# Node and edge features through graph-network layers with normalisation and feed-forward blocks

A Trainium2 kernel in raw Bass, and a series of changes to it. Each change is traced through the code, then its result is given.

The kernel walks 50000 nodes in 98 groups of 512 rows and 12800 padded edges in 25 groups, first in the five-stage software pipeline of `run_pipeline` and then in shorter passes built by `passes` and `node_passes`. SP moves tables between DRAM and SBUF, and Pool gathers and scatters rows and computes inverse roots with `ALU.pow`. The tensor engine multiplies and transposes into PSUM, ACT applies activations and row scalings, and DVE does the statistics, normalisations and sums. Order between engines, and most order that matters within one, comes from hand-placed semaphores, most of whose counts follow the group number. First and last groups are peeled as straight code with integer counts, while the middle runs in `Fori` loops whose counts are computed from a register.

## The inputs

The reference program's inputs, by name, type and shape:

~~~text
x: float32 [50000, 128]
src: int32 [12500]
dst: int32 [12500]
edge_attr_128: float32 [12500, 128]
edge_type_8: int32 [12500]
edge_weight: float32 [12500]
L0_gnn_g1: float32 [128]
L0_gnn_b1: float32 [128]
L0_gnn_g2: float32 [128]
L0_gnn_b2: float32 [128]
L0_gnn_eps_gin: float32 []
L0_gnn_Wg1: float32 [128, 128]
L0_gnn_bg1: float32 [128]
L0_gnn_Wg2: float32 [128, 128]
L0_gnn_bg2: float32 [128]
L0_gnn_Wf1: float32 [128, 512]
L0_gnn_bf1: float32 [512]
L0_gnn_Wf2: float32 [512, 128]
L0_gnn_bf2: float32 [128]
L1_gnn_eps: float32 [1]
L2_gnn_eps: float32 []
L2_gnn_W1: float32 [128, 128]
L2_gnn_b1: float32 [128]
L2_gnn_gamma: float32 [128]
L2_gnn_beta: float32 [128]
L2_gnn_W2: float32 [128, 128]
L2_gnn_b2: float32 [128]
L3_gnn_Wq: float32 [128, 128]
L3_gnn_bq: float32 [128]
L3_gnn_Wk: float32 [128, 128]
L3_gnn_bk: float32 [128]
L3_gnn_Wv: float32 [128, 128]
L3_gnn_bv: float32 [128]
L3_gnn_Wskip: float32 [128, 128]
L3_gnn_bskip: float32 [128]
~~~

## The kernel

This version passes the check below. Parts that the changes do not touch are left out, as marked.

~~~python
from contextlib import ExitStack
import concourse.bass as bass
from concourse import mybir
F32 = mybir.dt.float32
I32 = mybir.dt.int32
U8 = mybir.dt.uint8
ALU = mybir.AluOpType
ACT = mybir.ActivationFunctionType
P = 128
N = 50000
E = 12500
D = 128
DF = 4 * D
R = 4
G = P * R
NG = -(-N // G)
LAST = N - G
SEEN = (NG - 1) * G - LAST
EG = 25
EP = EG * G
ET = EG * R
FAR = 65536
LN_EPS = 1e-5
BN_EPS = 1e-5
SM_SCALE = float(D) ** -0.5
BIG = 1e30
MAP_P = 80
PC = 5
KC = 20
KW = EP // KC
PIPE = NG + EG
MAP_PUT, MAP_GET, PRE_GOT = 2, 12, 24
MAP_PAIRS = ET // PC // 2
# ... lines 34 to 39 left out
def node_row(q):
    if isinstance(q.i, int) and q.g == NG - 1:
        return LAST
    return q.g * G
def build(nc, a):
    ctx = ExitStack()
    with ctx:
        def sb(name, shape, dt=F32):
            return ctx.enter_context(nc.sbuf_tensor(name, shape, dt))
        def pb(name, shape=(P, G)):
            return ctx.enter_context(nc.psum_tensor(name, list(shape), F32))
        def sem(name):
            return ctx.enter_context(nc.semaphore(name))
        def pair(name):
            return [sem(name + "0"), sem(name + "1")]
        def f(t):
            return t.rearrange("p r d -> p (r d)")
        xA = nc.dram_tensor("table_a", (N + EP, D), F32).ap()
        Y = nc.dram_tensor("table_y", (N + G, D), F32).ap()
        xB = nc.dram_tensor("table_b", (N, D), F32).ap()
        xC = nc.dram_tensor("table_c", (N + EP, D), F32).ap()
        xC_edges = nc.dram_tensor("table_c_edges", (EP, D), F32).ap()
        newest = nc.dram_tensor("newest", (N, 1), I32).ap()
        dst_tab = nc.dram_tensor("dst_sorted", (EP + 2,), I32).ap()
        src_tab = nc.dram_tensor("src_sorted", (EP,), I32).ap()
        perm_tab = nc.dram_tensor("edge_order", (EP,), I32).ap()
# ... lines 66 to 75 left out
        COLS = ["g1", "b1", "g2", "b2", "bg1", "L2b1", "gamma", "beta", "bq", "bk", "bv"]
# ... lines 77 to 100 left out
        X = sb("X", [P, ET, D])
        H = sb("H", [P, ET, D])
        HT = H[:].rearrange("p t d -> p (t d)")
# ... lines 104 to 142 left out
        def rows4(ap):
            return ap.rearrange("(p r) d -> p r d", r=R)
        def store_rows(sp, table, q, buf):
            if isinstance(q.i, int) and q.g == NG - 1:
                return sp.dma_start(rows4(table[LAST + SEEN:N, :]), buf[SEEN // R:P])
            return sp.dma_start(rows4(table[span(q.g * G, G), :]), buf)
        def edge4(ap):
            return ap.rearrange("(r p) d -> p r d", p=P)
        def span(start, size):
            return slice(start, start + size) if isinstance(start, int) else bass.ds(start, size)
        def ge(eng, s, v):
            if not (isinstance(v, int) and v <= 0):
                eng.wait_ge(s, v)
        def after_wait(eng):
            eng.sem_inc(waited, 1)
        def bcast(t):
            return t[:].unsqueeze(1).to_broadcast([P, R, D])
# ... lines 160 to 181 left out
            for c, k in enumerate(("L0_gnn_eps_gin", "L1_gnn_eps", "L2_gnn_eps")):
                yield eps3[:, c:c + 1], a[k].partition_broadcast(P)
        CONST = 16 * len(list(const_dmas()))
        POOL_CONST, ROWS_READY, SETUP_DVE = 15, 17, 25
        BN_COV, BN_QUAD, BN_VAR, BN_DONE = 5, 7, 11, 1
        def run_pipeline(fori, step):
            def peeled(first, end):
                for s in range(first, end):
                    at_stage = [Group((s - lag) // 2, (s - lag) % 2, "N" if s - lag < NG else "E")
                                if 0 <= s - lag < PIPE else None for lag in range(5)]
                    step(s // 2, s % 2, *at_stage)
            def looped(first, end, kind, work=None):
                if work is not None or kind == "E":
                    for k in range(2):
                        step(first, k, *(Group(first + (k - lag) // 2, (k - lag) % 2, kind) for lag in range(5)),
                             work=work)
                    first += 1
                with fori(first, end) as i:
                    for k in range(2):
                        step(i, k, *(Group(i + (k - lag) // 2, (k - lag) % 2, kind) for lag in range(5)),
                             work=work)
            peeled(0, 2 * MAP_PUT)
            looped(MAP_PUT, MAP_GET, "N", "put")
            looped(MAP_GET, MAP_GET + MAP_PAIRS, "N", "get")
            looped(MAP_GET + MAP_PAIRS, PRE_GOT, "N")
            looped(PRE_GOT, NG // 2 - 1, "N", "pre")
            for s in (NG - 2, NG - 1):
                step(s // 2, s % 2, *(Group((s - lag) // 2, (s - lag) % 2, "N") for lag in range(5)), work="pre")
            peeled(NG, NG + 4)
            looped((NG + 4) // 2, (PIPE - 1) // 2, "E")
            peeled(PIPE - 1, PIPE + 4)
        def passes(fori, kind, lags, step):
            count = NG if kind == "N" else EG
            def peeled(first, end):
                for s in range(first, end):
                    step(*(Group((s - lag) // 2, (s - lag) % 2, kind) if 0 <= s - lag < count else None
                           for lag in range(lags + 1)))
            first, last = (lags + 1) // 2 + 1, (count - 1) // 2
            peeled(0, 2 * first)
            with fori(first, last) as i:
                for k in range(2):
                    step(*(Group(i + (k - lag) // 2, (k - lag) % 2, kind) for lag in range(lags + 1)))
            peeled(2 * last, count + lags)
        def edge_groups(fori, step):
            passes(fori, "E", 1, step)
        def node_passes(fori, step):
            def peeled(first, end):
                for s in range(first, end):
                    step(*(Group((s - lag) // 2, (s - lag) % 2, "N") if 0 <= s - lag < NG else None
                           for lag in range(5)))
            def looped(first, last, own):
                with fori(first, last) as i:
                    for k in range(2):
                        qs = [Group(i + (k - lag) // 2, (k - lag) % 2, "N") for lag in range(5)]
                        qs[0].own = own
                        step(*qs)
            peeled(0, 6)
            looped(3, EG, True)
            looped(EG, NG // 2 - 1, False)
            peeled(NG - 2, NG + 4)
        def own_pair(p):
            return p.i < EG if isinstance(p.i, int) else p.own
        def tile(ap, q, r):
            return ap[:, span(q * R + r, 1), :].rearrange("p o d -> p (o d)")
        x_loaded = pair("x_loaded")
        attr_got = pair("attr_got")
        var = {n: sem("var_" + n) for n in "123s"}
        nma_made, nmb_made = sem("nma_made"), sem("nmb_made")
        powc, pow2, pow3 = sem("powc"), sem("pow2"), sem("pow3")
        xb_made, xc_made, s_made = sem("xb_made"), sem("xc_made"), sem("s_made")
# ... lines 252 to 273 left out
            def __getitem__(self, name):
                return self.where[name][0]
            def at(self, name, n):
                _, k, total = self.where[name]
                return total * (n - 1) + k if total > 1 else n
# ... lines 279 to 294 left out
        PAIRS_N = NG // 2
        block = ctx.enter_context(nc.Block())
        @block.sync
        def _(sp):
# ... lines 299 to 318 left out
            def load(q):
# ... lines 320 to 322 left out
                sp.dma_start(xin[:, q.b], rows4(a["x"][span(node_row(q), G), :])).then_inc(x_loaded[q.b], 16)
            def step(i, k, fr, mi, ba, ta, od, work=None):
                if fr is not None and fr.kind == "N" and not (isinstance(fr.i, int) and fr.g == NG - 1):
                    load(Group(fr.i + (fr.b + 1) // 2, 1 - fr.b, "N"))
                if ta is not None:
                    sp.wait_ge(xA_made, ta.n)
                    if ta.kind == "N":
                        store_rows(sp, xA, ta, oA[:, ta.b]).then_inc(xA_stored[ta.b], 16)
                        sp.wait_ge(y_made, ta.n)
                        store_rows(sp, Y, ta, oB[:, ta.b]).then_inc(y_stored[ta.b], 16)
                    else:
                        sp.dma_start(edge4(xA[span(N + ta.j * G, G), :]), X[:, span(ta.j * R, R), :]).then_inc(xAe_stored[ta.b], 16)
                if work == "get":
                    c = 2 * (i - MAP_GET) + k
                    sp.wait_ge(map_got[k], 32 * PC * (i - MAP_GET + 1))
                    sp.dma_start(news_i[:, span(c * PC, PC)], newr[:, k, 0:PC]).then_inc(new_kept[k], 16)
                    sp.dma_start(newd_i[:, span(c * PC, PC)], newr[:, k, 8:8 + PC]).then_inc(new_kept[k], 16)
                if work == "pre":
                    sp.wait_ge(pre_got[k], 16 * R * (i - PRE_GOT + 1))
                    after_wait(sp)
                    sp.dma_start((X if k else H)[:, span((i - PRE_GOT) * R, R), :], gr[:, k]).then_inc(pre_kept[k], 16)
            load(Group(0, 0, "N"))
            run_pipeline(nc.sync.Fori, step)
            sp.wait_ge(ts_done, EG)
            for b in range(2):
                sp.wait_ge(map_put[b], 16 * PC * MAP_PAIRS)
            for g in range(NG):
                row = LAST if g == NG - 1 else g * G
# ... lines 351 to 356 left out
            for b in range(2):
                sp.wait_ge(l1_added[b], 16 * R * ((EG + 1 - b) // 2))
            def nb_load(p):
                ge(sp, nb["x"], nb.at("x", p.n - 2))
                after_wait(sp)
                sp.dma_start(xin[:, p.b], rows4(Y[span(node_row(p), G), :])).then_inc(nb_loaded[p.b], 16)
            def nb_step(p, before):
                if p is not None and not (isinstance(p.i, int) and p.g == NG - 1):
                    nb_load(Group(p.i + (p.b + 1) // 2, 1 - p.b, "N"))
                if before is not None:
                    sp.wait_ge(nb["x"], nb.at("x", before.n))
                    store_rows(sp, xB, before, oA[:, before.b]).then_inc(nb_stored[before.b], 16)
            nb_load(Group(0, 0, "N"))
            passes(nc.sync.Fori, "N", 1, nb_step)
            def q2_store(q, _):
                if q is not None:
                    sp.wait_ge(q2["x"], q2.at("x", q.n))
                    sp.dma_start(edge4(xC[span(N + q.g * G, G), :]), X[:, span(q.g * R, R), :]).then_inc(q2_stored[q.b], 16)
                    sp.dma_start(edge4(xC_edges[span(q.g * G, G), :]), X[:, span(q.g * R, R), :]).then_inc(q2_stored[q.b], 16)
            edge_groups(nc.sync.Fori, q2_store)
            def n2_load(p):
                ge(sp, n2["ta"], n2.at("ta", p.n - 2))
                after_wait(sp)
                ge(sp, n2["x2"], n2.at("x2", p.n - 2))
                after_wait(sp)
                sp.dma_start(xin[:, p.b], rows4(xB[span(node_row(p), G), :])).then_inc(n2_loaded[p.b], 16)
            def n2_step(p, mi, ba, ta, la):
                if p is not None and not (isinstance(p.i, int) and p.g == NG - 1):
                    n2_load(Group(p.i + (p.b + 1) // 2, 1 - p.b, "N"))
                if ba is not None:
                    sp.wait_ge(n2["xc"], n2.at("xc", ba.n))
                    store_rows(sp, xC, ba, oA[:, ba.b]).then_inc(n2_cst[ba.b], 16)
                if la is not None:
                    sp.wait_ge(n2["o"], n2.at("o", la.n))
                    store_rows(sp, a["out"], la, s2b[:, la.b]).then_inc(n2_ost[la.b], 16)
                if p is not None and p.b == 0 and own_pair(p):
                    sp.wait_ge(own_got, 16 * R * (p.i + 1))
                    after_wait(sp)
                    sp.dma_start(X[:, span(p.i * R, R), :], gr[:, 0]).then_inc(own_kept, 16)
            n2_load(Group(0, 0, "N"))
            node_passes(nc.sync.Fori, n2_step)
            for b in range(2):
                sp.wait_ge(n2_ost[b], 16 * PAIRS_N)
                sp.wait_ge(l3_put[b], 16 * R * ((EG + 1 - b) // 2))
        @block.gpsimd
        def _(pool):
            POOL = nc.gpsimd
# ... lines 404 to 421 left out
            pool.wait_ge(const_loaded, CONST)
            pool.wait_ge(setup_dve, SETUP_DVE)
            def inverse_root(out, in_):
                return POOL.tensor_tensor(out, in_, mhalf[:, 0:in_.shape[-1]], ALU.pow)
            def gather(dst, table, index, s):
                POOL.indirect_dma_start(dst, None, table, bass.IndirectOffsetOnAxis(ap=index, axis=0)).then_inc(s, 16)
            def indices(ring, lst, t, count, s, n):
                POOL.tensor_copy(ring[:, 0:count], lst[:, span(t, count)]).then_inc(s, 1)
                pool.wait_ge(s, n)
                after_wait(pool)
            def attr_gather(j, i, b):
                ge(pool, ta_done, j - 1)
                indices(ixr[:, b], perm_i, j * R, R, ix_attr, j + 1)
                for r in range(R):
                    gather(at[:, b, r, :], a["edge_attr_128"], ixr[:, b, r:r + 1], attr_got[b])
            def step(i, k, fr, mi, ba, ta, od, work=None):
                if fr is not None:
                    pool.wait_ge(var["1"], 3 * fr.n)
                    if fr.kind == "E":
                        pool.wait_ge(var["s"], 3 * (fr.j + 1))
                        ge(pool, xhs_made, fr.j)
                    ge(pool, xh1_made, fr.n - 1)
                    inverse_root(ro[:, 0:8 if fr.kind == "E" else 4], vinc[:, 0:8 if fr.kind == "E" else 4]).then_inc(powc, 1)
                if work == "put":
                    c = 2 * (i - MAP_PUT) + k
                    ge(pool, map_put[k], 16 * PC * (i - MAP_PUT))
                    indices(ixr[:, k], skip_or_dst, c * PC, PC, ix_put, 2 * c + 1)
                    indices(ixs[:, k], pos_i, c * PC, PC, ix_put, 2 * c + 2)
                    for t in range(PC):
                        POOL.indirect_dma_start(newest, bass.IndirectOffsetOnAxis(ap=ixr[:, k, t:t + 1], axis=0),
                                                ixs[:, k, t:t + 1], None, bounds_check=N - 1,
                                                oob_is_err=False).then_inc(map_put[k], 16)
                if work == "get":
                    c = 2 * (i - MAP_GET) + k
                    for b in range(2):
                        pool.wait_ge(map_put[b], 16 * PC * MAP_PAIRS)
                    ge(pool, new_kept[k], 32 * (i - MAP_GET))
                    indices(ixr[:, k], src_i, c * PC, PC, ix_got, 2 * c + 1)
# ... lines 460 to 474 left out
                if mi is not None:
                    pool.wait_ge(var["2"], 3 * mi.n)
                    ge(pool, xh2_made, mi.n - 1)
                    inverse_root(r2[:], vin2[:]).then_inc(pow2, 1)
                if ta is not None and ta.kind == "E":
                    for b in range(2):
# ... lines 481 to 489 left out
                if ba is not None:
                    pool.wait_ge(var["3"], 3 * ba.n)
                    ge(pool, xA_made, ba.n - 2)
                    ge(pool, y_made, ba.n - 2)
                    inverse_root(r3[:, ba.b], vin3[:]).then_inc(pow3, 1)
            run_pipeline(POOL.Fori, step)
            pool.wait_ge(xhs_made, EG)
# ... lines 497 to 501 left out
            for b in range(2):
                pool.wait_ge(xA_stored[b], 16 * PAIRS_N)
                pool.wait_ge(xAe_stored[b], 16 * ((EG + 1 - b) // 2))
                pool.wait_ge(new_kept[b], 32 * MAP_PAIRS)
                pool.wait_ge(y_put[b], 16 * R * ((EG + 1 - b) // 2))
            def l1_step(q, before):
                if q is not None:
# ... lines 509 to 522 left out
            def nb_step(p, before):
                if p is not None:
                    pool.wait_ge(nb["var"], 3 * p.n)
                    ge(pool, nb["x"], nb.at("x", p.n - 2))
                    inverse_root(r3[:, p.b], vin_nb[p.b][:]).then_inc(nb["pw"], 1)
            passes(POOL.Fori, "N", 1, nb_step)
            for b in range(2):
# ... lines 530 to 537 left out
                    for r in range(R):
                        gather(gr[:, q.b, r, :], xB, ixr[:, q.b, r:r + 1], l2_got[q.b])
                        gather(at[:, q.b, r, :], xB, ixs[:, q.b, r:r + 1], l2_own[q.b])
            edge_groups(POOL.Fori, l2_step)
            pool.wait_ge(bns["dve"], BN_VAR)
            inverse_root(bn[:, 5:6], bn[:, 4:5]).then_inc(bns["pw"], 1)
            def q2_step(q, mi, ba):
                if mi is not None:
                    pool.wait_ge(q2["var"], 3 * mi.n)
                    ge(pool, q2["x"], q2.at("x", mi.n - 1))
                    inverse_root(r2[:], vin2[:]).then_inc(q2["pw"], 1)
            passes(POOL.Fori, "E", 2, q2_step)
            pool.wait_ge(setup_dve, SETUP_DVE + 3)
            for b in range(2):
                pool.wait_ge(q2_stored[b], 32 * ((EG + 1 - b) // 2))
            def n2_step(p, mi, ba, ta, la):
                if p is not None:
                    pool.wait_ge(n2_loaded[p.b], 16 * (p.i + 1))
                    ge(pool, n2["y"], n2.at("y", p.n - 2))
                    POOL.tensor_tensor(at[:, p.b], xin[:, p.b], xin[:, p.b], ALU.add).then_inc(n2["x2"], 1)
                if ba is not None:
                    pool.wait_ge(n2["xc"], n2.at("xc", ba.n))
                    ge(pool, n2["z"], n2.at("z", ba.n - 1))
                    POOL.tensor_tensor(w["xb"][:], oA[:, ba.b], bcast(bsr), ALU.add).then_inc(n2["xcb"], 1)
                if ta is not None:
                    pool.wait_ge(n2["var2"], 3 * ta.n)
                    ge(pool, n2["o"], n2.at("o", ta.n - 2))
                    inverse_root(r3[:, ta.b], vin3[:]).then_inc(n2["pw2"], 1)
                if p is not None and p.b == 0 and own_pair(p):
                    ge(pool, own_kept, 16 * p.i)
                    indices(ixr[:, 0], newd_edge, p.i * R, R, own_ix, p.i + 1)
                    for r in range(R):
                        gather(gr[:, 0, r, :], xC_edges, ixr[:, 0, r:r + 1], own_got)
                if mi is not None:
                    pool.wait_ge(n2["var"], 3 * mi.n)
                    ge(pool, n2["xc"], n2.at("xc", mi.n - 1))
                    inverse_root(r2[:], vin2[:]).then_inc(n2["pw"], 1)
            node_passes(POOL.Fori, n2_step)
            for b in range(2):
                pool.wait_ge(n2_cst[b], 16 * PAIRS_N)
                pool.wait_ge(n2_ost[b], 16 * PAIRS_N)
            def l3_step(q, mi, ba, ta):
# ... lines 580 to 594 left out
                if ba is not None:
                    pool.wait_ge(l3["var"], 3 * ba.n)
                    ge(pool, l3["out"], l3.at("out", ba.n - 1))
                    inverse_root(r2[:], vin2[:]).then_inc(l3["pw"], 1)
            passes(POOL.Fori, "E", 3, l3_step)
        @block.tensor
# ... lines 601 to 622 left out
            def step(i, k, fr, mi, ba, ta, od, work=None):
                def mm3(c):
                    if c == 0:
                        pe.wait_ge(n2_made, ba.n)
                    ge(pe, gelu_made, 4 * ba.g + c - 1)
                    pe.matmul(pm3[c % 2][:], Wf1[:, c * P:(c + 1) * P], f(w["n2"][:]), start=True,
                              stop=True).then_inc(mm3_done, 1)
                if mi is not None:
                    if mi.kind == "N":
                        pe.wait_ge(h_made, mi.n)
                    else:
                        pe.wait_ge(he_made, mi.j + 1)
                    ge(pe, r_made, mi.n - 1)
                    if isinstance(mi.i, int) and mi.g == 0:
                        pe.wait_ge(setup_dve, SETUP_DVE)
                    pe.matmul(pm1[:], Wg1[:], f(w["h"][:]), start=True, stop=True).then_inc(mm1_done, 1)
                if ba is not None:
                    mm3(0)
                    mm3(1)
                if mi is not None:
                    pe.wait_ge(r_made, mi.n)
                    ge(pe, x1_made, mi.n - 1)
                    rows_times(pm2, w["r"], Wg2[:]).then_inc(mm2_done, 1)
                if ba is not None:
                    mm3(2)
                    mm3(3)
                if fr is not None and fr.kind == "E":
                    pe.wait_ge(xhs_made, fr.j + 1)
                    pe.wait_ge(h_made, NG)
                    ge(pe, hraw_made, fr.j)
                    transposes(pT1, lambda r: w["xhs"][:, r, :]).then_inc(ts_done, 1)
                    pe.wait_ge(attr_got[fr.b], 16 * R * (fr.i - NG // 2 + 1))
                    pe.wait_ge(n2_made, fr.n - 2)
                    transposes(pT2, lambda r: at[:, fr.b, r, :]).then_inc(ta_done, 1)
                if fr is not None:
                    pe.wait_ge(xh1_made, fr.n)
                    if fr.kind == "N":
                        ge(pe, h_made, fr.n - 1)
                    else:
                        pe.wait_ge(ms_made, fr.j + 1)
                    transposes(pT1, lambda r: w["xh1"][:, r, :]).then_inc(t1_done, 1)
                if ba is not None:
                    pe.wait_ge(gelu_made, 4 * ba.n)
                    ge(pe, u_made, ba.n - 1)
                    for r in range(R):
                        for c in range(4):
                            mm = pe.matmul(pm4[:, r * D:(r + 1) * D], gT[:, c, r * P:(r + 1) * P], Wf2[:, c, :],
                                           start=(c == 0), stop=(c == 3))
                    mm.then_inc(mm4_done, 1)
                if mi is not None:
                    pe.wait_ge(xh2_made, mi.n)
                    ge(pe, n2_made, mi.n - 1)
                    if fr is not None and fr.kind == "E":
                        pe.wait_ge(ma_made, fr.j + 1)
                    transposes(pT2, lambda r: w["xh2"][:, r, :]).then_inc(t2_done, 1)
# ... lines 678 to 785 left out
        def _(act):
            A = nc.scalar
# ... lines 788 to 794 left out
            def step(i, k, fr, mi, ba, ta, od, work=None):
                def gelu(c):
                    if c == 0:
                        ge(act, mm4_done, ba.n - 1)
                    act.wait_ge(mm3_done, 4 * ba.g + c + 1)
                    A.activation(gT[:, c, :], pm3[c % 2][:], ACT.Gelu, bias=bf1c[:, c:c + 1]).then_inc(gelu_made, 1)
                if mi is not None:
                    act.wait_ge(mm1_done, mi.n)
                    ge(act, mm2_done, mi.n - 1)
                    A.activation(f(w["r"][:]), pm1[:], ACT.Relu, bias=col["bg1"]).then_inc(r_made, 1)
                if ba is not None:
                    gelu(0)
                    gelu(1)
                if ta is not None:
                    act.wait_ge(nma_made, ta.n)
                    if ta.kind == "N":
                        ge(act, xA_stored[ta.b], 16 * ta.i)
                        out = lambda r: oA[:, ta.b, r, :]
                    else:
                        out = lambda r: tile(X, ta.j, r)
                    scale_rows(out, lambda r: ub[:, ta.b, r, :], lambda r: r3[:, ta.b, r:r + 1],
                               lambda r: nma[:, r:r + 1]).then_inc(xA_made, 1)
                if ba is not None:
                    gelu(2)
                    gelu(3)
                if fr is not None and fr.kind == "E":
                    act.wait_ge(ts_done, fr.j + 1)
                    ge(act, ma_made, fr.j)
                    A.activation(f(w["ms"][:]), pT1[:], ACT.Identity, bias=col["b1"], scale=col["g1"]).then_inc(ms_made, 1)
                if fr is not None:
                    act.wait_ge(t1_done, fr.n)
                    if fr.kind == "N":
                        ge(act, mm1_done, fr.n - 1)
                        A.activation(f(w["h"][:]), pT1[:], ACT.Identity, bias=b1s, scale=g1s).then_inc(h_made, 1)
                    else:
                        ge(act, he_made, fr.j)
                        A.activation(f(w["hraw"][:]), pT1[:], ACT.Identity, bias=b1s, scale=g1s).then_inc(hraw_made, 1)
                        act.wait_ge(ma_made, fr.j + 1)
                        ge(act, agg_made, fr.j)
                        A.activation(f(w["msg"][:]), f(w["ma"][:]), ACT.Relu).then_inc(msg_made, 1)
                if ta is not None:
                    act.wait_ge(nmb_made, 2 * ta.n)
                    if ta.kind == "N":
                        ge(act, y_stored[ta.b], 16 * ta.i)
                    else:
                        act.wait_ge(y_stored[ta.b], 16 * PAIRS_N)
                        ge(act, y_put[ta.b], 16 * R * (ta.i - NG // 2))
                    scale_rows(lambda r: oB[:, ta.b, r, :], lambda r: ub[:, ta.b, r, :],
                               lambda r: rb[:, r:r + 1], lambda r: nmb[:, r:r + 1]).then_inc(y_made, 1)
                if mi is not None:
                    act.wait_ge(t2_done, mi.n)
                    ge(act, mm3_done, 4 * (mi.n - 1))
                    A.activation(f(w["n2"][:]), pT2[:], ACT.Identity, bias=col["b2"], scale=col["g2"]).then_inc(n2_made, 1)
# ... lines 848 to 948 left out
        def _(dve):
            V = nc.vector
            def stats(src, k, s, n):
                for r in range(R):
                    last = V.bn_stats(stt[:, k, r, :], src(r))
                last.then_inc(s, 1)
                dve.wait_ge(s, 3 * n - 2)
                after_wait(dve)
                for r in range(R):
                    last = V.bn_aggr(mv[:, k, r, :], stt[:, k, r, :])
                last.then_inc(s, 1)
                dve.wait_ge(s, 3 * n - 1)
            def normalise(out, src, k, scale):
                for r in range(R):
                    last = V.tensor_scalar(out(r), src(r), mv[:, k, r, 0:1], scale[:, r:r + 1], ALU.subtract, ALU.mult)
                return last
            def variance(out, k):
                return V.tensor_scalar(out, mv[:, k, :, 1], LN_EPS, None, ALU.add)
# ... lines 967 to 997 left out
            V.tensor_copy(src_f[:], pm2[:, 2 * ET:3 * ET]).then_inc(setup_dve, 1)
            V.tensor_scalar(src_i[:], pm2[:, 2 * ET:3 * ET], float(N - 1), None, ALU.min).then_inc(setup_dve, 1)
            dve.wait_ge(setup_dve, SETUP_DVE)
            for c in range(KC):
                dve.wait_ge(dstb_loaded[c % 2], 16 * (c // 2 + 1))
# ... lines 1003 to 1006 left out
            def step(i, k, fr, mi, ba, ta, od, work=None):
# ... lines 1008 to 1016 left out
                if fr is not None:
# ... lines 1018 to 1020 left out
                    else:
                        dve.wait_ge(pre_kept[0], 16 * EG)
                        dve.wait_ge(pre_kept[1], 16 * EG)
                        x, xall = (lambda r: tile(X, fr.j, r)), X[:, span(fr.j * R, R), :]
                        stats(lambda r: tile(H, fr.j, r), 3, var["s"], fr.j + 1)
                        variance(vinc[:, 4:8], 3).then_inc(var["s"], 1)
                    stats(x, 0, var["1"], fr.n)
                    variance(vinc[:, 0:4], 0).then_inc(var["1"], 1)
                if mi is not None:
                    dve.wait_ge(mm2_done, mi.n)
                    dve.wait_ge(xb_made, mi.n)
                    ge(dve, s_made, mi.n - 1)
                    V.tensor_tensor(f(w["x1"][:]), pm2[:], f(w["xb"][:]), ALU.add).then_inc(x1_made, 1)
                    dve.wait_ge(x1_made, mi.n)
                    stats(lambda r: w["x1"][:, r, :], 1, var["2"], mi.n)
                    variance(vin2[:], 1).then_inc(var["2"], 1)
                    dve.wait_ge(xc_made, mi.n)
                    V.tensor_tensor(s2b[:, mi.b], w["xc"][:], w["x1"][:], ALU.add).then_inc(s_made, 1)
                if fr is not None:
                    dve.wait_ge(powc, fr.n)
                    if fr.kind == "E":
                        ge(dve, ts_done, fr.j)
                        normalise(lambda r: w["xhs"][:, r, :], lambda r: tile(H, fr.j, r), 3, ro[:, 4:8]).then_inc(xhs_made, 1)
                    ge(dve, t1_done, fr.n - 1)
                    normalise(lambda r: w["xh1"][:, r, :], x, 0, ro[:, 0:4]).then_inc(xh1_made, 1)
                    V.tensor_tensor(w["xb"][:], xall, bcast(bg2r), ALU.add).then_inc(xb_made, 1)
                    ge(dve, s_made, fr.n - 1)
                    V.tensor_tensor(w["xc"][:], xall, bcast(bf2r), ALU.add).then_inc(xc_made, 1)
                if mi is not None:
                    dve.wait_ge(pow2, mi.n)
                    ge(dve, t2_done, mi.n - 1)
                    normalise(lambda r: w["xh2"][:, r, :], lambda r: w["x1"][:, r, :], 1, r2).then_inc(xh2_made, 1)
                if fr is not None and fr.kind == "E":
                    dve.wait_ge(ms_made, fr.j + 1)
                    dve.wait_ge(ta_done, fr.j + 1)
                    ge(dve, msg_made, fr.j)
                    V.tensor_tensor(f(w["ma"][:]), pT2[:], f(w["ms"][:]), ALU.add).then_inc(ma_made, 1)
                if ba is not None:
                    dve.wait_ge(mm4_done, ba.n)
                    dve.wait_ge(s_made, ba.n)
                    V.tensor_tensor(f(ub[:, ba.b]), pm4[:], f(s2b[:, ba.b]), ALU.add).then_inc(u_made, 1)
                    dve.wait_ge(u_made, ba.n)
                    stats(lambda r: ub[:, ba.b, r, :], 2, var["3"], ba.n)
                    variance(vin3[:], 2).then_inc(var["3"], 1)
                if fr is not None and fr.kind == "E":
                    dve.wait_ge(msg_made, fr.j + 1)
# ... lines 1067 to 1079 left out
            def l1_step(q, before):
                if q is not None:
                    dve.wait_ge(l1_keys[q.b], 16 * (q.i + 1))
                    ge(dve, l1["sum"], l1.at("sum", q.n - 1))
                    for r in range(R):
                        last = V.tensor_scalar(gT[:, r, :], keys[:, q.b], src_f[:, span(q.g * R + r, 1)], None, ALU.is_equal)
                    last.then_inc(l1["same"], 1)
                    dve.wait_ge(l1["same"], l1.at("same", q.n))
                    for r in range(R):
                        last = V.tensor_tensor_reduce(out=l1_junk[r], in0=gT[:, r, :], in1=later_mask[:, r, :], scale=1.0,
                                                      scalar=0.0, op0=ALU.mult, op1=ALU.add, accum_out=sm[:, 0, r:r + 1])
                    last.then_inc(l1["count"], 1)
                    own = src_f[:, span(q.g * R, R)]
                    V.tensor_scalar(sm[:, 1, :], own, float(N), None, ALU.is_ge).then_inc(l1["far"], 1)
                    dve.wait_ge(l1["far"], l1.at("far", q.n))
                    V.scalar_tensor_tensor(out=sm[:, 2, :], in0=sm[:, 0, :], scalar=0.0, in1=sm[:, 1, :],
                                           op0=ALU.is_gt, op1=ALU.max).then_inc(l1["dup"], 1)
                    V.tensor_tensor(sm[:, 3, :], spare[:], own, ALU.subtract).then_inc(l1["away"], 1)
                    dve.wait_ge(l1["away"], l1.at("away", q.n))
                    V.tensor_tensor(sm[:, 4, :], sm[:, 3, :], sm[:, 2, :], ALU.mult).then_inc(l1["mul"], 1)
                    dve.wait_ge(l1["mul"], l1.at("mul", q.n))
                    ge(dve, l1_added[q.b], 16 * R * q.i)
                    V.tensor_tensor(sums_at[:, q.b, 0:R], sm[:, 4, :], own, ALU.add).then_inc(l1["idx"], 1)
            dve.wait_ge(pool_const, POOL_CONST + 2)
            for b in range(2):
                dve.wait_ge(y_put[b], 16 * R * ((EG + 1 - b) // 2))
            edge_groups(V.Fori, l1_step)
            dve.wait_ge(open_loaded, 16 * NG)
            V.tensor_scalar(open_rows[:], open_i[:], float(N), None, ALU.is_lt).then_inc(setup_dve, 1)
            dve.wait_ge(setup_dve, SETUP_DVE + 1)
            V.tensor_scalar(open_rows[:, NG - 1, :], open_rows[:, NG - 1, :], fresh[:], None, ALU.mult).then_inc(setup_dve, 1)
            dve.wait_ge(l1["rows"], l1.at("rows", EG))
            for b in range(2):
                dve.wait_ge(l1_added[b], 16 * R * ((EG + 1 - b) // 2))
            def nb_step(p, before):
                if p is not None:
                    dve.wait_ge(nb_loaded[p.b], 16 * (p.i + 1))
                    stats(lambda r: xin[:, p.b, r, :], p.b, nb["var"], p.n)
                    variance(vin_nb[p.b][:], p.b).then_inc(nb["var"], 1)
                if before is not None:
                    dve.wait_ge(nb["pw"], nb.at("pw", before.n))
                    ge(dve, nb_stored[before.b], 16 * before.i)
                    ge(dve, nb["gram"], nb.at("gram", before.n - 2))
                    normalise(lambda r: oA[:, before.b, r, :], lambda r: xin[:, before.b, r, :], before.b, r3[:, before.b]).then_inc(nb["x"], 1)
# ... lines 1124 to 1146 left out
            for b in range(2):
                dve.wait_ge(new_kept[b], 32 * MAP_PAIRS)
            dve.wait_ge(l2["ix"], l2.at("ix", 2 * EG))
            V.tensor_scalar(newd_edge[:], newd_i[:], float(-N), 0.0, ALU.add, ALU.max).then_inc(setup_dve, 1)
            dve.wait_ge(l2["gram"], l2.at("gram", EG))
            dve.wait_ge(nb["gram"], NG)
            B, dn = bns["dve"], [0]
# ... lines 1154 to 1178 left out
            chain(V.tensor_tensor(bn[:, 8:9], bn[:, 7:8], bn_a, ALU.mult))
            V.tensor_tensor(bn_b, bn[:, 8:9], col["beta"], ALU.add).then_inc(bns["ready"], BN_DONE)
            dve.wait_ge(l2["x"], EG)
            def q2_step(q, mi, ba):
                if ba is not None:
                    dve.wait_ge(q2["pw"], q2.at("pw", ba.n))
                    normalise(lambda r: tile(X, ba.g, r), lambda r: ub[:, ba.b, r, :], 1, r2).then_inc(q2["x"], 1)
                if mi is not None:
                    dve.wait_ge(q2["rt"], q2.at("rt", mi.n))
                    V.scalar_tensor_tensor(out=ub[:, mi.b], in0=X[:, span(mi.g * R, R), :], scalar=2.0, in1=w["ms"][:],
                                           op0=ALU.mult, op1=ALU.add).then_inc(q2["y"], 1)
                    dve.wait_ge(q2["y"], q2.at("y", mi.n))
                    ge(dve, q2["x"], q2.at("x", mi.n - 1))
                    stats(lambda r: ub[:, mi.b, r, :], 1, q2["var"], mi.n)
                    variance(vin2[:], 1).then_inc(q2["var"], 1)
            passes(V.Fori, "E", 2, q2_step)
            def n2_step(p, mi, ba, ta, la):
                if la is not None:
                    dve.wait_ge(n2["pw2"], n2.at("pw2", la.n))
                    ge(dve, n2["o"], n2.at("o", la.n - 1))
                    V.scalar_tensor_tensor(out=nma[:], in0=mv[:, 2, :, 0], scalar=-1.0, in1=r3[:, la.b],
                                           op0=ALU.mult, op1=ALU.mult).then_inc(n2["nm"], 1)
                if ba is not None:
                    dve.wait_ge(n2["pw"], n2.at("pw", ba.n))
                    ge(dve, n2_cst[ba.b], 16 * ba.i)
                    ge(dve, n2["tc"], n2.at("tc", ba.n - 2))
                    ge(dve, n2["xcb"], n2.at("xcb", ba.n - 2))
                    normalise(lambda r: oA[:, ba.b, r, :], lambda r: w["xh1"][:, r, :], 1, r2).then_inc(n2["xc"], 1)
                if ta is not None:
                    dve.wait_ge(n2["mm3"], n2.at("mm3", ta.n))
                    dve.wait_ge(n2["xcb"], n2.at("xcb", ta.n))
                    ge(dve, n2["o"], n2.at("o", ta.n - 2))
                    V.tensor_tensor(f(ub[:, ta.b]), pm4[:], f(w["xb"][:]), ALU.add).then_inc(n2["z"], 1)
                    dve.wait_ge(n2["z"], n2.at("z", ta.n))
                    ge(dve, n2["nm"], n2.at("nm", ta.n - 1))
                    stats(lambda r: ub[:, ta.b, r, :], 2, n2["var2"], ta.n)
                    variance(vin3[:], 2).then_inc(n2["var2"], 1)
                if mi is not None:
                    dve.wait_ge(n2["rt"], n2.at("rt", mi.n))
                    dve.wait_ge(n2["x2"], n2.at("x2", mi.n))
                    ge(dve, n2["xc"], n2.at("xc", mi.n - 1))
                    V.tensor_tensor(w["xh1"][:], at[:, mi.b], w["ms"][:], ALU.add).then_inc(n2["y"], 1)
                    dve.wait_ge(n2["y"], n2.at("y", mi.n))
                    stats(lambda r: w["xh1"][:, r, :], 1, n2["var"], mi.n)
                    variance(vin2[:], 1).then_inc(n2["var"], 1)
            node_passes(V.Fori, n2_step)
            for b in range(2):
                dve.wait_ge(n2_cst[b], 16 * PAIRS_N)
                dve.wait_ge(n2_ost[b], 16 * PAIRS_N)
            dve.wait_ge(own_kept, 16 * EG)
            def l3_step(q, mi, ba, ta):
                if ta is not None:
                    dve.wait_ge(l3["pw"], l3.at("pw", ta.n))
                    ge(dve, l3_put[ta.b], 16 * R * ta.i)
                    normalise(lambda r: oA[:, ta.b, r, :], lambda r: ub[:, ta.b, r, :], 1, r2).then_inc(l3["out"], 1)
                if mi is not None:
                    n = mi.n
# ... lines 1236 to 1240 left out
                    V.tensor_tensor_scan(f(M[:]), f(w["hraw"][:]), f(w["ms"][:]), -BIG if first else Mb[:, R - 1, D - 1:D],
                                         ALU.add, ALU.max).then_inc(l3["m"], 1)
                    dve.wait_ge(l3["m"], l3.at("m", n))
                    ge(dve, l3["p"], l3.at("p", n - 1))
# ... lines 1245 to 1251 left out
                    dve.wait_ge(l3["e1"], l3.at("e1", n))
                    V.tensor_tensor(f(w["x1"][:]), f(w["xhs"][:]), f(M[:]), ALU.subtract).then_inc(l3["e2"], 1)
                    V.tensor_tensor(f(w["xh2"][:]), f(w["ms"][:]), f(M[:]), ALU.subtract).then_inc(l3["lm"], 1)
                if ba is not None:
# ... lines 1256 to 1258 left out
                    for r in range(R):
                        last = V.scalar_tensor_tensor(out=ub[:, ba.b, r, :], in0=pG[:, r * D:(r + 1) * D], scalar=sm[:, 5, r:r + 1],
                                                      in1=bases[ba.b][:, r, :], op0=ALU.mult, op1=ALU.add)
                    last.then_inc(l3["z"], 1)
                    dve.wait_ge(l3["z"], l3.at("z", ba.n))
                    ge(dve, l3["out"], l3.at("out", ba.n - 1))
# ... lines 1265 to 1289 left out
_INS = ["x", "src", "dst", "edge_attr_128", "L0_gnn_g1", "L0_gnn_b1", "L0_gnn_g2", "L0_gnn_b2", "L0_gnn_eps_gin",
# ... lines 1291 to 1294 left out
def kernel(**inputs):
# ... lines 1296 to 1301 left out
    for name in _INS:
# ... lines 1303 to 1305 left out
        args[name] = nc.dram_tensor(f"in_{name}_dram", v.shape, _mybir.dt.from_np(v.dtype), kind="ExternalInput").ap()
    args["out"] = nc.dram_tensor("out_dram", (N, D), F32, kind="ExternalOutput").ap()
# ... lines 1308 to 1311 left out
~~~

## The check

Each version is built for the chip and then run in the instruction-level simulator with its race detector on. The run must end, and the outputs must be finite and agree with the reference within bounds. A version can fail by a data race (a PSUM bank conflict among them), a semaphore race, a deadlock, NaN or inf, wrong values, a read of memory that it has not written, or a refusal by the build. The simulator fills memory that was never written with NaN and refuses most reads of bytes that still belong to an earlier tile.

## Change 1, to the kernel above

~~~diff
--- before.py
+++ after.py
@@ -191,11 +191,6 @@
                                 if 0 <= s - lag < PIPE else None for lag in range(5)]
                     step(s // 2, s % 2, *at_stage)
             def looped(first, end, kind, work=None):
-                if work is not None or kind == "E":
-                    for k in range(2):
-                        step(first, k, *(Group(first + (k - lag) // 2, (k - lag) % 2, kind) for lag in range(5)),
-                             work=work)
-                    first += 1
                 with fori(first, end) as i:
                     for k in range(2):
                         step(i, k, *(Group(i + (k - lag) // 2, (k - lag) % 2, kind) for lag in range(5)),
@@ -216,7 +211,7 @@
                 for s in range(first, end):
                     step(*(Group((s - lag) // 2, (s - lag) % 2, kind) if 0 <= s - lag < count else None
                            for lag in range(lags + 1)))
-            first, last = (lags + 1) // 2 + 1, (count - 1) // 2
+            first, last = (lags + 1) // 2, (count - 1) // 2
             peeled(0, 2 * first)
             with fori(first, last) as i:
                 for k in range(2):
@@ -235,8 +230,8 @@
                         qs = [Group(i + (k - lag) // 2, (k - lag) % 2, "N") for lag in range(5)]
                         qs[0].own = own
                         step(*qs)
-            peeled(0, 6)
-            looped(3, EG, True)
+            peeled(0, 4)
+            looped(2, EG, True)
             looped(EG, NG // 2 - 1, False)
             peeled(NG - 2, NG + 4)
         def own_pair(p):
@@ -1188,7 +1183,6 @@
                     V.scalar_tensor_tensor(out=ub[:, mi.b], in0=X[:, span(mi.g * R, R), :], scalar=2.0, in1=w["ms"][:],
                                            op0=ALU.mult, op1=ALU.add).then_inc(q2["y"], 1)
                     dve.wait_ge(q2["y"], q2.at("y", mi.n))
-                    ge(dve, q2["x"], q2.at("x", mi.n - 1))
                     stats(lambda r: ub[:, mi.b, r, :], 1, q2["var"], mi.n)
                     variance(vin2[:], 1).then_inc(q2["var"], 1)
             passes(V.Fori, "E", 2, q2_step)
~~~

The change starts the loops of `run_pipeline`, `passes` and `node_passes` one pair earlier by dropping peeled steps, and removes DVE's wait on `q2["x"]` before `stats` in `q2_step`. Two things are to be checked: whether DVE's `normalise` has finished reading `mv[:, 1]` before the next group's `bn_aggr` writes it, and whether every register-computed wait count is right in the first iteration now looped.

In DVE's `q2_step` the `ba` branch comes first: `normalise` reads `mv[:, 1]` and `r2`. The `mi` branch then issues `V.scalar_tensor_tensor(out=ub[:, mi.b], ...)`, which raises `q2["y"]`, and `dve.wait_ge(q2["y"], q2.at("y", mi.n))` stands ahead of `stats`. The Trainium skill's page "PSUM — Partial Sum Buffer" states that VectorE's queue is strict FIFO, so that completion lies behind the `normalise`. `bn_aggr` is issued past the wait, when `mv[:, 1]` has been read.

`ge` drops a wait only for an integer at or below 0; a register count is always waited for. The put loop starts at `i` = 2 with `ta` = (0, 1), so `16 * ta.i` and `16 * PC * (i - MAP_PUT)` are 0. The get loop and the edge loop likewise start with `i - MAP_GET` and `ta.i - NG // 2` at 0. In `passes` with one lag, `i` = 1 makes `before.n - 2` equal 0; with two lags `mi.n - 1` is 1. In `node_passes`, `i` = 2 gives `la.n - 1` = 0 and `ta.n - 2` = 0. For 0, `at` returns 0 here, since `gram` of `nb` and `o` of `n2` are each a chain of one name, and a semaphore that counts up from 0 meets it.

Verdict: it passes the check.

Result: the version passed the check.

## Change 2, on top of change 1

~~~diff
--- before.py
+++ after.py
@@ -1204,7 +1204,6 @@
                     ge(dve, n2["o"], n2.at("o", ta.n - 2))
                     V.tensor_tensor(f(ub[:, ta.b]), pm4[:], f(w["xb"][:]), ALU.add).then_inc(n2["z"], 1)
                     dve.wait_ge(n2["z"], n2.at("z", ta.n))
-                    ge(dve, n2["nm"], n2.at("nm", ta.n - 1))
                     stats(lambda r: ub[:, ta.b, r, :], 2, n2["var2"], ta.n)
                     variance(vin3[:], 2).then_inc(n2["var2"], 1)
                 if mi is not None:
~~~

The change removes DVE's wait on `n2["nm"]` ahead of the `stats` call on `ub[:, ta.b]` in `n2_step`. Two things are to be checked: whether the instruction that makes `nma` has finished reading `mv[:, 2, :, 0]` before the next group's `bn_aggr` writes it, and whether Pool's `inverse_root` has read `vin3` before `variance` writes it again.

In each step of DVE's `n2_step` the `la` branch issues `V.scalar_tensor_tensor(out=nma[:], in0=mv[:, 2, :, 0], ...)` for group `la.n`, which is `ta.n - 1`. Later in the same step the `ta` branch issues `V.tensor_tensor(f(ub[:, ta.b]), pm4[:], ...)`, which raises `n2["z"]`, and `dve.wait_ge(n2["z"], n2.at("z", ta.n))` still stands ahead of `stats`. DVE's queue is strict FIFO, so the completion of that sum lies behind the instruction that makes `nma`. `bn_aggr` with `k` = 2 is issued only past this wait, after the old means have been read.

Pool's `inverse_root(r3[:, ta.b], vin3[:])` raises `n2["pw2"]` when it completes. Before DVE reaches `variance(vin3[:], 2)` for group `ta.n`, the `la` branch of the same step has passed `dve.wait_ge(n2["pw2"], n2.at("pw2", la.n))`, which asks for group `ta.n - 1`. When group 2 is written, group 1's inverse root has finished, and so on up to group 98. The single `vin3` is free at each write.

Verdict: it passes the check.

Result: the version passed the check.

## Change 3, on top of change 1

~~~diff
--- before.py
+++ after.py
@@ -230,8 +230,8 @@
                         qs = [Group(i + (k - lag) // 2, (k - lag) % 2, "N") for lag in range(5)]
                         qs[0].own = own
                         step(*qs)
-            peeled(0, 4)
-            looped(2, EG, True)
+            peeled(0, 6)
+            looped(3, EG, True)
             looped(EG, NG // 2 - 1, False)
             peeled(NG - 2, NG + 4)
         def own_pair(p):
@@ -437,6 +437,10 @@
                         ge(pool, xhs_made, fr.j)
                     ge(pool, xh1_made, fr.n - 1)
                     inverse_root(ro[:, 0:8 if fr.kind == "E" else 4], vinc[:, 0:8 if fr.kind == "E" else 4]).then_inc(powc, 1)
+                if mi is not None:
+                    pool.wait_ge(var["2"], 3 * mi.n)
+                    ge(pool, xh2_made, mi.n - 1)
+                    inverse_root(r2[:], vin2[:]).then_inc(pow2, 1)
                 if work == "put":
                     c = 2 * (i - MAP_PUT) + k
                     ge(pool, map_put[k], 16 * PC * (i - MAP_PUT))
@@ -1183,6 +1187,7 @@
                     V.scalar_tensor_tensor(out=ub[:, mi.b], in0=X[:, span(mi.g * R, R), :], scalar=2.0, in1=w["ms"][:],
                                            op0=ALU.mult, op1=ALU.add).then_inc(q2["y"], 1)
                     dve.wait_ge(q2["y"], q2.at("y", mi.n))
+                    ge(dve, q2["x"], q2.at("x", mi.n - 1))
                     stats(lambda r: ub[:, mi.b, r, :], 1, q2["var"], mi.n)
                     variance(vin2[:], 1).then_inc(q2["var"], 1)
             passes(V.Fori, "E", 2, q2_step)
~~~

The change adds to Pool's `step`, ahead of the `work` branches, a block computing `r2` and incrementing `pow2`, keeps the later block, and restores the `q2["x"]` wait and six peeled node steps. Two things are to be checked: whether `pow2` reaches `mi.n` only once that group's `r2` is ready, and whether no write of `r2` overlaps DVE's `normalise` into `w["xh2"]`.

DVE raises `var["2"]` three times per group, and both Pool blocks wait for `3 * mi.n`. Each block ends in `.then_inc(pow2, 1)`, so `pow2` rises by 2 per group. After group 1 it stands at 2, and `dve.wait_ge(pow2, mi.n)` for group 2 is met before that group's `r2` exists.

For group 1 the new block brings `pow2` to 1, which releases the `normalise` into `w["xh2"]`. The later block's `ge(pool, xh2_made, mi.n - 1)` has count 0 and is dropped, so its write can overlap that read.

An earlier clash lies on Pool alone. At `s` = 1 `work` is None, both blocks ask only for `var["2"]` at 3, and neither waits on `pow2`. The second write of `r2` starts with nothing showing the first complete; it needs no progress of DVE, so it is met first. By the Trainium skill's "GPSIMD Engine Reference" each core keeps its own 16 partitions, so this pair alone would not harm a chip; the doubled count could.

Verdict: it fails with a data race.

Result: the version failed with a data race.

~~~text
RaceCondition: Single-core race (core 0)
WRITE(r2) without proper synchronization with prior op WRITE(r2) which is Pool instruction #23, but this WRITE is only synchronized with Pool instructions through #21.
Prior Instruction I-1200 :  PL TensorTensor wait:S[var_2]>=3 out=[dt.float32@r2_set:[[4, 128], [1, 4]]] in=[dt.float32@vin2_set:[[4, 128], [1, 4]], dt.float32@mhalf_set:[[12, 128], [1, 4]]] op=AluOpType.pow  update:S[pow2]++1
Current Instruction I-1202 :  PL TensorTensor wait:S[var_2]>=3 out=[dt.float32@r2_set:[[4, 128], [1, 4]]] in=[dt.float32@vin2_set:[[4, 128], [1, 4]], dt.float32@mhalf_set:[[12, 128], [1, 4]]] op=AluOpType.pow  update:S[pow2]++1
~~~

## Change 4, on top of change 1

~~~diff
--- before.py
+++ after.py
@@ -1183,6 +1183,7 @@
                     V.scalar_tensor_tensor(out=ub[:, mi.b], in0=X[:, span(mi.g * R, R), :], scalar=2.0, in1=w["ms"][:],
                                            op0=ALU.mult, op1=ALU.add).then_inc(q2["y"], 1)
                     dve.wait_ge(q2["y"], q2.at("y", mi.n))
+                    ge(dve, q2["x"], q2.at("x", mi.n - 1))
                     stats(lambda r: ub[:, mi.b, r, :], 1, q2["var"], mi.n)
                     variance(vin2[:], 1).then_inc(q2["var"], 1)
             passes(V.Fori, "E", 2, q2_step)
~~~

The change puts a DVE wait on `q2["x"]` for group `mi.n - 1` back ahead of `stats` in `q2_step`. Two things are to be checked: whether the `normalise` that raises `q2["x"]` to that count is always issued by DVE before the wait, and whether `mv[:, 1]` has been read by that `normalise` before `bn_aggr` writes it for the next group.

In step `s` of `passes(V.Fori, "E", 2, q2_step)`, `mi` is group `s - 1` and `ba` is group `s - 2`, so `ba.n` equals `mi.n - 1`. The `ba` branch stands first and issues `normalise(...)` with `.then_inc(q2["x"], 1)` before the restored wait asks for that same group. At `s` = 1 the argument of `at` is 0 and `ge` drops the integer count; the loop's first trip has `mi` = (0, 1) and asks for `n` = 1. That `normalise` needs `q2["pw"]` for `ba.n`, which Pool makes from the `vin2` of the step before, waiting for `q2["var"]` at `3 * ba.n` and `q2["x"]` of group `ba.n - 1`, both raised by DVE in the step before. No circle forms.

`normalise` is four `tensor_scalar` reading `mv[:, 1]`, and the fourth carries the increment. DVE's queue is strict FIFO, so the count covers all four. `bn_aggr` comes after the wait, behind the four `bn_stats`, so it writes `mv[:, 1]` when the old values have been used. The wait on `q2["y"]`, raised behind the same `normalise`, already gives that order.

Verdict: it passes the check.

Result: the version passed the check.
